# A change to a kernel

A Trainium2 kernel in raw Bass. Each change is traced through the code before it is run; then its result is given, and at the end why.

## The inputs

The reference program's inputs, by name, type and shape:

~~~text
x: float32 [32, 100, 128]
ctx_1024: float32 [32, 1444, 128]
mask_BxS2_bf1: bool [32, 1444]
g_xattn: float32 [2]
g_ffn: float32 [2]
L0_xattn_Wq1: float32 [128, 128]
L0_xattn_Wk1: float32 [128, 128]
L0_xattn_Wv1: float32 [128, 128]
L0_xattn_Wq2: float32 [128, 128]
L0_xattn_Wk2: float32 [128, 128]
L0_xattn_Wv2: float32 [128, 128]
L0_xattn_fc1_w: float32 [128, 128]
L0_xattn_fc1_b: float32 [128]
L0_xattn_fc2_w: float32 [128, 128]
L0_xattn_fc2_b: float32 [128]
L0_xattn_ln1_g: float32 [128]
L0_xattn_ln1_b: float32 [128]
L0_xattn_ln2_g: float32 [128]
L0_xattn_ln2_b: float32 [128]
L0_xattn_ln3_g: float32 [128]
L0_xattn_ln3_b: float32 [128]
L0_ffn_w_gate: float32 [512, 128]
L0_ffn_w_up: float32 [512, 128]
L0_ffn_w_down: float32 [128, 512]
L1_xattn_Wq: float32 [128, 128]
L1_xattn_bq: float32 [128]
L1_xattn_Wk: float32 [128, 128]
L1_xattn_bk: float32 [128]
L1_xattn_Wv: float32 [128, 128]
L1_xattn_bv: float32 [128]
L1_xattn_Wo: float32 [128, 128]
L1_xattn_bo: float32 [128]
L1_ffn_Wq: float32 [128, 128]
L1_ffn_bq: float32 [128]
L1_ffn_Wk: float32 [128, 128]
L1_ffn_bk: float32 [128]
L1_ffn_Wv: float32 [128, 128]
L1_ffn_bv: float32 [128]
L1_ffn_Wo: float32 [128, 128]
L1_ffn_bo: float32 [128]
L1_ffn_gW: float32 [128, 8]
L1_ffn_gb: float32 [8]
L1_ffn_W1: float32 [8, 128, 256]
L1_ffn_b1: float32 [8, 256]
L1_ffn_W2: float32 [8, 256, 128]
L1_ffn_b2: float32 [8, 128]
L1_ffn_ln1_g: float32 [128]
L1_ffn_ln1_b: float32 [128]
L1_ffn_ln2_g: float32 [128]
L1_ffn_ln2_b: float32 [128]
~~~

## The kernel

This version passes the check below. Parts that the changes do not touch are left out, as marked.

~~~python
from contextlib import ExitStack
import concourse.bass as bass
from concourse import mybir
F32 = mybir.dt.float32
F32R = mybir.dt.float32r
BF16 = mybir.dt.bfloat16
U8 = mybir.dt.uint8
U32 = mybir.dt.uint32
ALU = mybir.AluOpType
ACT = mybir.ActivationFunctionType
AX = mybir.AxisListType
D = 128
T = 100
S = 1444
BATCH = 32
GROUP = 4
GROUPS = BATCH // GROUP
TG = GROUP * T
HEADS, HD = 16, 8
HG = 4
HQ = HEADS * T
KT = -(-S // D)
REST = S - (KT - 1) * D
CHUNK = 482
SPAD = 3 * CHUNK
PADK = KT * D
CHUNKS = [(c * CHUNK, min(CHUNK, S - c * CHUNK)) for c in range(3)]
QCH = -(-HQ // D)
PAIRED = 2 * 2 * T
INNER = 512
# ... lines 31 to 33 left out
DK_SCALE = float(HD) ** -0.5
# ... lines 35 to 39 left out
PAIRS_ROW = 4
# ... lines 41 to 47 left out
A_NORMS, A_TURNS, UNITS = 6, 5, BATCH // GROUP
# ... lines 49 to 76 left out
att_free att_ready b_chain b_cleared consts_loaded ht_loaded kh_ready kl_ready m_turn_psum mx_ready nm_ready
ones_ready pen_ready0 pen_stored pt_ready pv_done q_ready qbd_ready qexp_ready quotient_ready rd_ready ring_drained
ring_filled setup_chain st_psum v_cleared v_drained v_filled wsum_psum wsum_ready
""".split()
C_SIGNALS = """
attx_psum back_psum big_loaded c_chain c_cleared fe_ready fk_psum fk_ready fo_psum fpT_psum fpT_ready fq_psum
# ... lines 83 to 92 left out
def build(nc, x, ctxn, ctxt, mask, wpack, cpack, rpack, kpack, w1, w2, b2, wgu, out):
    with ExitStack() as ctx:
        def sb(name, shape, dt=F32):
            return ctx.enter_context(nc.sbuf_tensor(name, shape, dt))
        def dram(name, shape):
            return nc.dram_tensor(name, shape, F32, kind="Internal").ap()
        def places(name, count):
            return [ctx.enter_context(nc.semaphore(f"{name}{p}")) for p in range(count)]
        t = Shared()
        t.sem = {n: ctx.enter_context(nc.semaphore(n)) for n in SIGNALS}
        t.ct_loaded, t.ks_loaded = places("ct_loaded", 2), places("ks_loaded", 2)
        t.att_stored = places("att_stored", GROUP)
        t.qrow_loaded, t.mask_loaded = places("qrow_loaded", 2), places("mask_loaded", 2)
        t.psum = ctx.enter_context(nc.psum_tensor("psum", [D, 8, 512], F32))
        pen_dram = dram("pen_scratch", [BATCH, S])
        x1 = dram("x1_scratch", [T, BATCH, D])
        gates = dram("gates_scratch", [UNITS, EXPERTS * TG])
        h3t = dram("h3t_scratch", [D, BATCH * T])
        att = dram("att_scratch", [D, BATCH * PAIRED])
        t.W = sb("W", [D, WPACK])
        t.C = sb("C", [D, CPACK])
        t.R = sb("R", [T, RPACK])
        t.K = sb("K", [D, KPACK])
        t.B2 = sb("B2", [EXPERTS, D])
        t.M12 = sb("M12", [D, 2 * D])
        t.wq_int = sb("wq_int", [D, 3 * INNER], BF16)
        t.wscale = sb("wscale", [D, 12])
        t.tanhs = sb("tanhs", [T, 4])
        t.ones = sb("ones", [D, D])
        t.cut_row = sb("cut_row", [1, D], BF16)
        t.xbq = sb("xbq", [D, 8])
        t.carrier = sb("carrier", [1, 1])
        t.ident = t.K[:, K_ID:K_ID + D]
        t.mask16 = t.K[:, K_M16:K_M16 + HEADS]
        def w(name):
            return t.W[:, WCOL[name]:WCOL[name] + D]
        def col(name):
            return t.C[:, CCOL[name]:CCOL[name] + 1]
        def row(name):
            return t.R[:, RROW[name]:RROW[name] + D].unsqueeze(1).to_broadcast([T, GROUP, D])
        def bank(b, rows=D, cols=512, at=0):
            return t.psum[0:rows, b, at:at + cols]
        def tok_bank(b):
            return t.psum[0:T, b, :].rearrange("p (j d) -> p j d", j=GROUP)
        def ts_(j, n=T):
            return slice(j * n, (j + 1) * n)
        def linker(dve, chain):
            state = {"n": 0, "base": 0}
            def link(ins, plain=False):
                state["n"] += 1
                ins.then_inc(chain, 1)
                dve.wait_ge(chain, state["base"] + state["n"])
                if plain:
                    nc.vector.memset(t.carrier[:, :], 0.0)
            return link, state
# ... lines 148 to 154 stand in the diff
        sem, wscale = t.sem, t.wscale
        WRAW = ctx.enter_context(nc.sbuf_tensor("WRAW", [D, 3 * INNER], F32))
        WTMP = ctx.enter_context(nc.sbuf_tensor("WTMP", [D, 3 * INNER], F32))
        MB = ctx.enter_context(nc.sbuf_tensor("MB0", [BATCH, S], U8))
        PEN = ctx.enter_context(nc.sbuf_tensor("PEN", [BATCH, S], F32))
        PENR = ctx.enter_context(nc.sbuf_tensor("PENR", [BATCH, S], F32R))
        any_key = ctx.enter_context(nc.sbuf_tensor("any_key", [BATCH, 1], F32))
        block = ctx.enter_context(nc.Block())
        @block.sync
        def _(sp):
            for dst, src in ((WRAW, wgu), (MB, mask), (t.W, wpack), (t.C, cpack), (t.K, kpack),
                             (t.R, rpack.partition_broadcast(T)), (t.B2, b2)):
                sp.dma_start(dst[:, :], src).then_inc(sem["consts_loaded"], 16)
            sp.wait_ge(sem["pen_ready0"], 1)
            sp.dma_start(pen_dram, PENR[:, :].bitcast(F32)).then_inc(sem["pen_stored"], 16)
            sp.wait_ge(sem["pen_stored"], 16)
        @block.gpsimd
        def _(pool):
            nc.gpsimd.memset(t.cut_row[:, :], -CUT)
            nc.gpsimd.memset(t.ones[:, :], 1.0).then_inc(sem["ones_ready"], 1)
        @block.scalar
        def _(act):
            act.wait_ge(sem["consts_loaded"], 112)
            nc.scalar.activation(t.tanhs[:, :], t.R[:, RTANH:RTANH + 4], ACT.Tanh)
            nc.scalar.mul(t.xbq[:, 0:1], t.col("xq"), DK_SCALE)
            nc.scalar.mul(t.xbq[:, 1:2], t.col("fq"), DK_SCALE)
            nc.scalar.mul(t.xbq[:, 2:6], t.C[:, CSTACK:CSTACK + 4], DK_SCALE)
            for n in range(2):
                act.wait_ge(sem["m_turn_psum"], n + 1)
                nc.scalar.copy(t.M12[:, t.ts_(n, D)], t.bank(n, D, D))
        @block.tensor
        def _(pe):
            mm = nc.tensor.matmul
            pe.wait_ge(sem["consts_loaded"], 112)
            for n, (a, b) in enumerate((("q1T", "k1T"), ("q2T", "k2T"))):
                mm(t.bank(n, D, D), t.w(a), t.w(b), start=True, stop=True).then_inc(sem["m_turn_psum"], 1)
# ... lines 191 to 214 left out
def stage_a(nc, t, x, ctxn, ctxt, x1, h3t):
    with ExitStack() as ctx:
        def sb(name, shape, dt=F32):
            return ctx.enter_context(nc.sbuf_tensor("a_" + name, shape, dt))
        psum, K, wscale, tanhs, ident = t.psum, t.K, t.wscale, t.tanhs, t.ident
        w, col, row, bank, tok_bank = t.w, t.col, t.row, t.bank, t.tok_bank
        def places(name, count):
            return [nc.alloc_semaphore(name=f"{name}{p}") for p in range(count)]
        ours = nc.snapshot_sems()
        sem = {n: nc.alloc_semaphore(name=n) for n in A_SIGNALS}
        ct_loaded, cn_loaded, x_loaded = places("a_ct_loaded", 3), places("a_cn_loaded", 3), places("a_x_loaded", UNITS)
        var, rstd_ready, shifted, normed = (places(n, A_NORMS) for n in ("a_var", "a_rstd", "a_shifted", "a_normed"))
        turned, tokT = places("a_turned", A_TURNS), places("a_tokT", A_TURNS)
        x1_stored, h3t_stored = places("x1_stored", 4), places("h3t_stored", 2)
        XIN = sb("XIN", [T, UNITS, GROUP, D])
# ... lines 230 to 233 left out
        P = sb("P", [D, 2 * SPAD + 2 * KT * T])
# ... lines 235 to 267 left out
        VS = P[0:T, 2 * TG:2 * TG + 2 * INNER].rearrange("p (m j d) -> p m j d", m=2, j=GROUP)
# ... lines 269 to 291 left out
        def _(sp):
            def load_keys(m):
                sp.dma_start(CT[:, m % 3, 0:S], ctxt[m]).then_inc(ct_loaded[m % 3], 16)
            def load_values(m):
                sp.dma_start(CN[:, m % 3, 0:KT - 1, :],
                             ctxn[m][0:(KT - 1) * D, :].rearrange("(k p) d -> p k d", p=D)).then_inc(cn_loaded[m % 3], 16)
                sp.dma_start(CN[0:REST, m % 3, KT - 1, :], ctxn[m][(KT - 1) * D:S, :]).then_inc(cn_loaded[m % 3], 16)
            for u in range(UNITS):
                sp.dma_start(XIN[:, u, :, :], x[:, u * GROUP:(u + 1) * GROUP, :]).then_inc(x_loaded[u], 16)
# ... lines 301 to 313 left out
            for u in range(UNITS + 1):
                if u < UNITS:
                    sp.wait_ge(sem["a_out_ready"], u + 1)
                    sp.dma_start(x1[:, u * GROUP:(u + 1) * GROUP, :], XIN[:, u, :, :]).then_inc(x1_stored[u % 4], 16)
                if u:
                    sp.wait_ge(sem["hout_ready"], u)
                    sp.dma_start(h3t[:, (u - 1) * TG:u * TG], HOUT[:, (u - 1) % 2, :]).then_inc(h3t_stored[(u - 1) % 2], 16)
# ... lines 321 to 325 left out
        def _(pool):
            pl = nc.gpsimd
            pl.memset(half[:, :], -0.5)
            pl.memset(CT[:, :, S:SPAD], 0.0)
# ... lines 330 to 374 left out
        def _(act):
# ... lines 376 to 400 left out
            def rotated1(u):
# ... lines 402 to 404 left out
                nc.scalar.copy(VS[:, u % 2, :, :], tok_bank(2)).then_inc(sem["v1_ready"], 1)
# ... lines 406 to 408 left out
            ticks(((normalise(1, lambda u: U[:, u % 2], lambda u: Y[:, u]), 3),
                   (normalise(0, lambda u: XIN[:, u], lambda u: H[:, u % 3]), 0),
# ... lines 411 to 444 left out
            def front_middle(s):
                if due(s, 4) is not None:
                    rectify(s, due(s, 4))
                if due(s, 9) is not None:
                    normalise(4, lambda u: XIN[:, u], lambda u: Y[:, u])(due(s, 9))
# ... lines 450 to 497 left out
            for tick in range(UNITS + 3):
# ... lines 499 to 508 left out
                at(normalise(5, lambda u: XIN[:, u], lambda u: U5[:, u % 2]), 3)
# ... lines 510 to 522 left out
        def _(pe):
# ... lines 524 to 564 left out
            def weigh1(u):
# ... lines 566 to 569 left out
                for j in range(GROUP):
                    last = mm(bank(6, T, D, j * D), E1T[:, u % 2, t.ts_(j)], VS[:, u % 2, j, :], start=True, stop=True)
# ... lines 572 to 740 left out
        def _(dve):
# ... lines 742 to 758 left out
            def enter(u):
                dve.wait_ge(x_loaded[u], 16)
                moments(0, u, XIN[:, u])
# ... lines 762 to 815 left out
            def outcome(s, u):
                dve.wait_ge(sem["y3_ready"], u + 1)
                link(v.scalar_tensor_tensor(out=XIN[:, u, :, :], in0=Y3[:, u % 2, :, :], scalar=tanhs[:, 0:1], in1=XIN[:, u, :, :],
                                            op0=ALU.mult, op1=ALU.add))
                moments(4, u, XIN[:, u])
# ... lines 821 to 869 left out
            def leave(u):
                dve.wait_ge(sem["down_psum"], (u + 1) * GROUP)
                for j in range(GROUP):
                    last = v.scalar_tensor_tensor(out=XIN[:, u, j, :], in0=tok_bank(2)[:, j, :], scalar=sm[:, u % 2, 11, j:j + 1],
                                                  in1=XIN[:, u, j, :], op0=ALU.mult, op1=ALU.add)
                last.then_inc(sem["a_out_ready"], 1)
                dve.wait_ge(sem["a_out_ready"], u + 1)
                moments(5, u, XIN[:, u])
# ... lines 878 to 899 left out
            half = 1 if p < 2 else 0
            c, tile = divmod(used[half], TILES_ROW)
            used[half] += 1
            mains.append((half, tile, c, kt, p))
    assert used == [3 * TILES_ROW] * 2
    return mains
MAINS = main_maxima()
EARLY = sum(kt > 8 for _, _, _, kt, _ in MAINS)
def max_tile(i):
    if i < len(MAINS):
        return MAINS[i][0:3]
    return None, 2 * TILES_ROW, i - len(MAINS)
def ring_jobs(g, j, last):
    nxt = not last or j + 1 < GROUP
    after = not last or j + 2 < GROUP
    jobs = [((g, j + 1, "result", 0), PHASES * 1 + 4)]
    for i, (_, _, _, kt, p) in enumerate(MAINS):
        if i < EARLY and after:
            jobs.append(((g, j + 2, "max", i), PHASES * kt + p))
        if i >= EARLY and nxt:
            jobs.append(((g, j + 1, "max", i), PHASES * kt + p))
    if not last:
        jobs += [((g + 1, 0, "query", r), PHASES * kt + 4) for r, kt in QUERY_SLOTS[j]]
    if nxt:
        jobs += [((g, j + 1, "value", r), PHASES * (r + 2) + 4) for r in range(3)]
        jobs += [((g, j + 1, "max", len(MAINS) + c), PHASES * (c + 5) + 4) for c in range(3)]
        jobs.append(((g, j + 1, "turn", 0), PHASES * 8 + 4))
    if after:
        jobs += [((g, j + 2, "key", r), PHASES * (r + 6) + 4) for r in range(3)]
    return sorted(jobs, key=lambda job: job[1])
def first_ring_jobs():
    jobs = [(0, 0, "query", r) for r in range(Q_JOBS)] + [(0, 0, "key", r) for r in range(3)]
    for i in range(MAXES):
        jobs.append((0, 0, "max", i))
        if i % 12 == 3 and i < len(MAINS):
            jobs.append((0, 0, "value", i // 12))
# ... lines 936 to 942 stand in the diff
        sem, psum, K, W, xbq = t.sem, t.psum, t.K, t.W, t.xbq
        w, col, bank, ts_ = t.w, t.col, t.bank, t.ts_
        HT = sb("HT", [D, TG])
        QT = sb("QT", [D, 2, TG])
        QF = sb("QF", [D, TG])
        QH = sb("QH", [D, TG], F32R)
        QR = sb("QR", [D, 2, PAIRS_ROW, TG], F32R)
        CT = sb("CT", [D, 2, SPAD])
        V = sb("V", [D, 2, KT, 8, 32])
        MB = sb("MB", [D, 2, S], U8)
        KF = sb("KF", [D, SPAD])
        KH = sb("KH", [D, 2, S], F32R)
        KL = sb("KL", [D, S], F32R)
        KS = sb("KS", [D, 2, PAIRS_ROW, PADK], F32R)
        QBD = sb("QBD", [D, 2, 8 * T], F32R)
        QBL = sb("QBL", [D, 2, 2 * LEFT], F32R)
        QS = sb("QS", [D, 2, 8 * T], F32R)
        PT = sb("PT", [D, 2, HG, TG])
        OD = sb("OD", [D, PAIRED])
        RD = sb("RD", [D, PAIRED // 2])
        AO = sb("AO", [D, GROUP, PAIRED])
        part_max = sb("part_max", [D, QCH, 3])
        mx = sb("mx", [D, 16])
        NMH = sb("NMH", [QCH, D], F32R)
        NML = sb("NML", [QCH, D], F32R)
        def wait(engine, semaphore, value):
            if not (isinstance(value, int) and value <= 0):
                engine.wait_ge(semaphore, value)
        order = first_ring_jobs()
        starts = {}
        for g in range(GROUPS):
            for j in range(GROUP):
                starts[g, j] = len(order)
                order += [job for job, _ in ring_jobs(g, j, g == GROUPS - 1)]
        END = len(order)
# ... lines 978 to 993 left out
        def _(sp):
            def load_ct(g, j):
                sp.dma_start(CT[:, j % 2, 0:S], ctxt[g * GROUP + j]).then_inc(t.ct_loaded[j % 2], 16)
            def load_mask(g, j):
                sp.dma_start(MB[:, j % 2, :], mask[g * GROUP + j].partition_broadcast(D)).then_inc(t.mask_loaded[j % 2], 16)
            def load_ht(g):
                sp.dma_start(HT[:, :], h3t[:, bass.ds(g * TG, TG)]).then_inc(sem["ht_loaded"], 16)
            def stack_keys(g, j):
                n = g * GROUP + j
                sp.wait_ge(sem["kl_ready"], n + 1)
                for r, part in enumerate((KH[:, j % 2, :], KH[:, j % 2, :], KL[:, :])):
                    sp.dma_start(KS[r:D:4, j % 2, :, 0:S].bitcast(F32), part.bitcast(F32)).then_inc(t.ks_loaded[j % 2], 16)
                sp.dma_start(KS[PEN_ROW:PEN_ROW + ROW + 1:ROW, j % 2, :, 0:S].bitcast(F32),
                             pen_dram[n].unsqueeze(0).unsqueeze(1).to_broadcast([2, PAIRS_ROW, S]))\
                    .then_inc(t.ks_loaded[j % 2], 16)
            def stack_maxima(g, j):
                sp.wait_ge(sem["nm_ready"], g * GROUP + (j + 1))
                for r, part in enumerate((NMH, NML)):
                    rows = slice(MAX_ROW + 4 * r, MAX_ROW + 4 * r + ROW + 1, ROW)
                    sp.dma_start(QS[rows, j % 2, 0:TILES_ROW * D].bitcast(F32),
                                 part[0:2 * TILES_ROW, :].bitcast(F32)).then_inc(t.qrow_loaded[j % 2], 16)
                    sp.dma_start(QS[rows, j % 2, TILES_ROW * D:].bitcast(F32),
                                 part[2 * TILES_ROW:QCH, 0:2 * LEFT].bitcast(F32)).then_inc(t.qrow_loaded[j % 2], 16)
            def store(g, j):
                sp.dma_start(att[:, bass.ds((g * GROUP + j) * PAIRED, PAIRED)], AO[:, j % GROUP, :]).then_inc(t.att_stored[j % GROUP], 16)
            def slots(g, first, last):
                for j in range(GROUP):
                    if not last or j + 1 < GROUP:
                        if not first or j:
                            sp.wait_ge(sem["att_ready"], g * GROUP + j)
                            store(g, j - 1)
                        stack_maxima(g, j + 1)
                    if not last or j + 3 < GROUP:
                        load_ct(g, j + 3)
                        load_mask(g, j + 3)
                    if j == GROUP - 1 and g + 2 < GROUPS:
                        load_ht(g + 2)
                    if not last or j + 2 < GROUP:
                        stack_keys(g, j + 2)
            load_ht(0)
# ... lines 1034 to 1051 stand in the diff
            for j in range(GROUP):
                sp.wait_ge(t.att_stored[j], 16 * GROUPS)
        @block.gpsimd
        def _(pool):
            pl = nc.gpsimd
            pl.memset(part_max[:, :, :], 0.0)
            pl.memset(KS[:, :, :, S:].bitcast(F32), 0.0)
            pl.memset(mx[:, :], 0.0).then_inc(sem["b_cleared"], 1)
            def spread_tiles(g, j):
                n = g * GROUP + j
                q = ts_(j % GROUP)
                pool.wait_ge(sem["q_ready"], g + (j // GROUP + 1))
                wait(pool, sem["mx_ready"], n - 1)
                pl.tensor_tensor(QBD[:, j % 2, :].rearrange("p (h q) -> p h q", h=8),
                                 QT[:, (n // GROUP) % 2, q].unsqueeze(1).to_broadcast([D, 8, T]),
                                 K[:, K_M8:K_M8 + 8].unsqueeze(2).to_broadcast([D, 8, T]), ALU.mult)
                pl.tensor_tensor(QBL[:, j % 2, :].rearrange("p (b q) -> p b q", b=2),
                                 QT[:, (n // GROUP) % 2, (j % GROUP + 1) * T - LEFT:(j % GROUP + 1) * T].unsqueeze(1).to_broadcast([D, 2, LEFT]),
                                 K[:, K_ML:K_ML + 2].unsqueeze(2).to_broadcast([D, 2, LEFT]), ALU.mult)\
                    .then_inc(sem["qbd_ready"], 1)
            def spread_stacks(g, j):
                n = g * GROUP + j
                q = ts_(j % GROUP)
                wait(pool, sem["st_psum"], (n - 1) * 2 * KT)
                pl.tensor_tensor(QS[:, j % 2, :].rearrange("p (s h q) -> p s h q", s=PAIRS_ROW, h=2),
                                 QR[:, (n // GROUP) % 2, :, q].bitcast(F32).unsqueeze(2).to_broadcast([D, PAIRS_ROW, 2, T]),
                                 K[:, K_M2:K_M2 + 2].unsqueeze(1).unsqueeze(3).to_broadcast([D, PAIRS_ROW, 2, T]),
                                 ALU.mult).then_inc(sem["qexp_ready"], 1)
            def low_keys(g, j):
                n = g * GROUP + j
                pool.wait_ge(sem["kh_ready"], 3 * (n + 1))
                wait(pool, t.ks_loaded[(j + 1) % 2], (2 * g + (j - 1) // 2 + 1) * 16 * KS_DMAS)
                wait(pool, sem["st_psum"], (n - 1) * 2 * KT)
                pl.tensor_tensor(KL[:, :], KF[:, 0:S], KH[:, j % 2, :].bitcast(F32), ALU.subtract).then_inc(sem["kl_ready"], 1)
            def divide(g, j):
                n = g * GROUP + j
                q = (j - 1) % GROUP
                pool.wait_ge(sem["rd_ready"], n + 1)
                wait(pool, t.att_stored[q], (g + (j - 1) // GROUP) * 16)
                pl.tensor_tensor(AO[:, q, :].rearrange("p (b c t) -> p b c t", b=2, c=2),
                                 OD[:, :].rearrange("p (b c t) -> p b c t", b=2, c=2),
                                 RD[:, :].rearrange("p (b t) -> p b t", b=2).unsqueeze(2).to_broadcast([D, 2, 2, T]),
                                 ALU.mult).then_inc(sem["quotient_ready"], 1)
                pool.wait_ge(sem["quotient_ready"], n)
                both = AO[:, q, :].rearrange("p (b c) -> p b c", b=2)
                bias = t.C[:, CCOL["xv0"]:CCOL["xv0"] + 2].unsqueeze(2).to_broadcast([D, 2, 2 * T])
                pl.tensor_tensor(both, both, bias, ALU.add).then_inc(sem["att_ready"], 1)
            pl.memset(V[:, :, 0:KT - 1, :, 16:32], 1.0)
# ... lines 1100 to 1105 stand in the diff
            spread_tiles(0, 1)
            spread_stacks(0, 1)
            pl.memset(KS[:, 1, :, 0:S].bitcast(F32), 1.0).then_inc(sem["b_cleared"], 1)
            low_keys(0, 1)
            def slots(g, first, last):
                for j in range(GROUP):
                    if not first or j:
                        divide(g, j)
                    if not last or j + 2 < GROUP:
                        spread_tiles(g, j + 2)
                        low_keys(g, j + 2)
                        spread_stacks(g, j + 2)
            slots(0, True, False)
            for g in range(1, GROUPS - 1):
                slots(g, False, False)
            slots(GROUPS - 1, False, True)
            divide(GROUPS - 1, GROUP)
        @block.scalar
        def _(act):
            def high_keys(at, ahead, g, j, c):
                n = g * GROUP + j
                at_, size = CHUNKS[c]
                act.wait_ge(sem["ring_drained"], drained_by(at, ahead) + 1)
                wait(act, t.ks_loaded[j % 2], (2 * g + j // 2) * 16 * KS_DMAS)
                nc.scalar.copy(KH[:, j % 2, at_:at_ + size], KF[:, at_:at_ + size]).then_inc(sem["kh_ready"], 1)
            def value(at, ahead, g, j, i):
                act.wait_ge(sem["v_filled"], values_by(at, ahead) + 1)
                b = RING[at % len(RING)]
                rows_ = V[:, j % 2, :, :, :].rearrange("p k g c -> p (k g) c")
                if i < 2:
                    nc.scalar.copy(rows_[:, 32 * i:32 * i + 32, 0:16],
                                   bank(b).rearrange("p (g c) -> p g c", c=16)).then_inc(sem["v_drained"], 1)
                else:
                    nc.scalar.copy(rows_[:, 64:88, 0:16], bank(b, D, 3 * D).rearrange("p (g c) -> p g c", c=16))
                    nc.scalar.copy(rows_[0:REST, 88:96, 0:16],
                                   bank(b, REST, D, 3 * D).rearrange("p (g c) -> p g c", c=16)).then_inc(sem["v_drained"], 1)
            def gather(n):
                act.wait_ge(sem["pv_done"], n * KT)
                wait(act, sem["att_ready"], n - 1)
                nc.scalar.copy(OD[:, :], bank(6, D, PAIRED)).then_inc(sem["att_free"], 1)
            def exponent(n, kt, a):
                act.wait_ge(sem["st_psum"], n * 2 * KT + (2 * kt + a + 1))
# ... lines 1148 to 1169 left out
            act.wait_ge(sem["v_cleared"], 2)
# ... lines 1171 to 1180 left out
        def _(pe):
            mm = nc.tensor.matmul
            pe.wait_ge(sem["b_cleared"], 2)
# ... lines 1184 to 1234 left out
            def score_piece(g, j, kt, p):
# ... lines 1236 to 1244 left out
                for s in (2 * a, 2 * a + 1):
                    m = mm(bank(p, D, 2 * T, (s % 2) * 2 * T), KS[rows, j % 2, s, kt * D:(kt + 1) * D],
# ... lines 1247 to 1254 left out
                    pe.wait_ge(sem["v_drained"], 3 * (n + 1))
                for b in range(2):
                    for r in range(4):
                        m = mm(psum[32 * r:32 * r + 32, 6, b * 2 * T:(b + 1) * 2 * T], V[:, j % 2, kt, 4 * b + r, :],
                               PT[:, kt % 2, 2 * b + r // 2, (r % 2) * 2 * T:(r % 2 + 1) * 2 * T],
                               start=(kt == 0 and b == 0), stop=(kt == KT - 1), tile_position=(0, 32 * r),
                               skip_group_check=True)
                m.then_inc(sem["pv_done"], 1)
            def slots(g, first, last):
                for j in range(GROUP):
                    jobs = ring_jobs(g, j, last)
                    def some(k):
                        for i, (what, where) in enumerate(jobs):
                            if where == k:
                                job(*place(g, j, i), *what)
                    for kt in range(KT):
                        ahead = (j, kt + 1) if kt + 1 < KT else (j + 1, 0)
                        for p in range(4):
                            some(PHASES * kt + p)
                            if not last or ahead[0] < GROUP:
                                score_piece(g, *ahead, p)
                        some(PHASES * kt + 4)
                        weigh(g, j, kt)
            for i, what in enumerate(first_ring_jobs()):
                job(i, 0, *what)
            pe.wait_ge(sem["v_cleared"], 2)
            for p in range(4):
                score_piece(0, 0, 0, p)
            slots(0, True, False)
            for g in range(1, GROUPS - 1):
                slots(g, False, False)
            slots(GROUPS - 1, False, True)
            job(END, 0, GROUPS - 1, GROUP + 1, "result", 0)
        @block.vector
        def _(dve):
            v = nc.vector
# ... lines 1291 to 1297 stand in the diff
                p = j % 2
                b = RING[at % len(RING)]
                drained = sem["ring_drained"]
                done = drained_by(at, ahead) + 1
                dve.wait_ge(sem["ring_filled"], done)
                if kind == "query" and i < 3:
                    if i == 0:
                        wait(dve, sem["qexp_ready"], n - GROUP)
                    c, size = Q_PARTS[i]
                    ts(QT[:, g % 2, c:c + size], bank(b, D, size), DK_SCALE, xbq[:, 0:1], ALU.mult, ALU.add)\
                        .then_inc(drained, 1)
                elif kind == "query":
                    s = i - 3
                    ts(QF[:, :], bank(b, D, TG), DK_SCALE, xbq[:, 2 + s:3 + s], ALU.mult, ALU.add)\
                        .then_inc(drained, 1)
                    dve.wait_ge(drained, done)
                    link(v.tensor_copy(QH[:, :], QF[:, :]))
                    m = v.scalar_tensor_tensor(out=QR[:, g % 2, s, :], in0=QH[:, :].bitcast(F32), scalar=K[:, K_NEG1:K_NEG1 + 1],
                                               in1=QF[:, :], op0=ALU.mult, op1=ALU.add)
                    if s == PAIRS_ROW - 1:
                        m.then_inc(sem["q_ready"], 1)
                        dve.wait_ge(sem["q_ready"], g + (j // GROUP + 1))
                    else:
                        link(m)
                elif kind == "key":
                    if i == 0:
                        dve.wait_ge(t.mask_loaded[p], (2 * g + (j // 2 + 1)) * 16)
                        wait(dve, sem["kl_ready"], n)
                    c, size = CHUNKS[i]
                    v.scalar_tensor_tensor(out=KF[:, c:c + size], in0=bank(b, D, size), scalar=col("xk"),
                                           in1=MB[:, p, c:c + size], op0=ALU.add, op1=ALU.mult).then_inc(drained, 1)
                elif kind == "result":
                    wait(dve, sem["att_ready"], n - 2)
                    v.reciprocal(RD[:, :], bank(b, D, PAIRED // 2)).then_inc(drained, 1)
                    dve.wait_ge(drained, done)
                    v.memset(t.carrier[:, :], 0.0).then_inc(sem["rd_ready"], 1)
# ... lines 1334 to 1341 left out
                else:
                    wait(dve, t.qrow_loaded[1 - p], (2 * g + (j - 1) // 2 + 1) * 64)
                    dve.wait_ge(sem["qexp_ready"], n + 1)
                    link(v.tensor_copy(NMH[:, :], bank(b, QCH, D)))
                    v.tensor_tensor(NML[:, :], bank(b, QCH, D), NMH[:, :].bitcast(F32), ALU.subtract)\
                        .then_inc(sem["nm_ready"], 1)
                    dve.wait_ge(sem["nm_ready"], n + 1)
                    v.memset(t.carrier[:, :], 0.0).then_inc(drained, 1)
            def slots(g, first, last):
                for j in range(GROUP):
                    for i, (what, _) in enumerate(ring_jobs(g, j, last)):
                        if what[2] != "value":
                            drain(*place(g, j, i), *what)
            for i, what in enumerate(first_ring_jobs()):
                if what[2] != "value":
                    drain(i, 0, *what)
            first_links = state["n"]
            state["n"], state["base"] = 0, first_links
            slots(0, True, False)
            assert state["n"] == B_LINKS, state["n"]
            for g in range(1, GROUPS - 1):
                state["n"] = 0
                state["base"] = g * B_LINKS + first_links
                slots(g, False, False)
            state["n"] = 0
            state["base"] = (GROUPS - 1) * B_LINKS + first_links
            slots(GROUPS - 1, False, True)
            drain(END, 0, GROUPS - 1, GROUP + 1, "result", 0)
def stage_c(nc, t, x1, att, gates, w1, w2, out):
    with ExitStack() as ctx:
        def sb(name, shape, dt=F32):
            return ctx.enter_context(nc.sbuf_tensor("c_" + name, shape, dt))
        def places(name, count):
            return [ctx.enter_context(nc.semaphore(f"{name}{p}")) for p in range(count)]
        psum, K, tanhs, ident = t.psum, t.K, t.tanhs, t.ident
        w, col, row, bank, tok_bank = t.w, t.col, t.row, t.bank, t.tok_bank
# ... lines 1378 to 1386 stand in the diff
        H = sb("H", [T, 3, GROUP, D])
        HT = sb("HT", [D, TG])
        OT = sb("OT", [D, TG])
        FQ = sb("FQ", [D, 2, TG])
        FK = sb("FK", [D, 2, TG])
        KBD = sb("KBD", [D, 2, GROUP, TG])
        VS = sb("VS", [T, 2, GROUP, HEADS, 32])
        P = sb("P", [T, 2, HQ // 2])
        PT = sb("PT", [T, 2, 2, TG])
        OS = sb("OS", [D, TG])
        U = sb("U", [T, 2, GROUP, D])
        U2 = sb("U2", [T, 2, GROUP, D])
        U3 = sb("U3", [T, 2, GROUP, D])
        OUT = sb("OUT", [T, 2, GROUP, D])
        HE = sb("HE", [D, 2, 2, TG])
        WT = sb("WT", [EXPERTS, 2, TG])
        G = (sb("G", [D, EXPERTS, TG])[:, :, :], KBD[:, :, :, :].rearrange("p a j k -> p (a j) k"))
        YF = sb("YF", [D, TG])
        W1 = sb("W1", [D, FT * D])
        W2 = sb("W2", [D, FT * D])
        rows = sb("rows", [T, 3, D])
        peak = sb("peak", [T, 2, 8])
        inv = sb("inv", [T, 2, HEADS])
        gt = sb("gt", [T, UNITS, 7, GROUP * EXPERTS])
        gi = sb("gi", [T, 2, GROUP * EXPERTS], U32)
        sm = sb("sm", [T, 2, 2, GROUP])
        stats_ = sb("stats", [T, C_NORMS, 2, GROUP, 6])
        mv = sb("mv", [T, C_NORMS, 2, GROUP, 2])
        ve = sb("ve", [T, C_NORMS, 2, GROUP])
        rs = sb("rs", [T, C_NORMS, 2, GROUP])
        nb = sb("nb", [T, C_NORMS, 2, GROUP])
        half = sb("half", [T, GROUP])
        LAST = UNITS - 1
        SLOTS = 2 * GROUP
        PIECES = UNITS * SLOTS
        block = ctx.enter_context(nc.Block())
        def wide(r):
# ... lines 1424 to 1444 stand in the diff
                             gt[:, u, 6, :],
                             allow_slow_non_contiguous=True).then_inc(sem["w_stored"], 16)
                sp.wait_ge(sem["w_stored"], 16 * (u + 1))
                if u == 1:
                    sp.wait_ge(sem["fs_psum"], PIECES)
                if u >= 2:
                    sp.wait_ge(sem["moe_g_ready"], 2 * EXPERTS * (u - 1))
                    sp.wait_ge(sem["yT_psum"], u - 1)
                sp.dma_start(G[u % 2].rearrange("p e k -> p (e k)"), gates[u].partition_broadcast(D)).then_inc(g_loaded[u % 2], 16)
                sp.dma_start(WT[:, u % 2, :], gates[u].rearrange("(e k) -> e k", e=EXPERTS)).then_inc(g_loaded[u % 2], 16)
            def store(u):
                sp.wait_ge(sem["out_ready"], u + 1)
                sp.dma_start(out[:, u * GROUP:(u + 1) * GROUP, :], OUT[:, u % 2, :, :]).then_inc(stored[u % 2], 16)
            for u in range(UNITS):
                spread_gates(u)
                if u >= 3:
                    store(u - 3)
            for u in range(UNITS - 3, UNITS):
                store(u)
            for place in range(2):
                sp.wait_ge(stored[place], 16 * UNITS // 2)
        @block.gpsimd
# ... lines 1467 to 1474 stand in the diff
            def bias_in(u):
                pool.wait_ge(loaded[u % 2], 16 * (HEADS + 1) * (u // 2 + 1))
                pl.tensor_tensor(XIN[:, u % 2, :, :], XIN[:, u % 2, :, :], wide(0), ALU.add).then_inc(sem["xin_ready"], 1)
            def bias_middle(u):
                pool.wait_ge(turned[0], u + 1)
                pl.tensor_tensor(H[:, u % 3, :, :], H[:, u % 3, :, :], row("fbo"), ALU.add).then_inc(sem["hb_ready"], 1)
            def bias_out(u):
                pool.wait_ge(normed[0], u + 1)
                pl.tensor_tensor(X[:, u, :, :], X[:, u, :, :], wide(2), ALU.add).then_inc(sem["xb_ready"], 1)
            def spread(u):
                pool.wait_ge(sem["fk_ready"], u + 1)
                if u >= 2:
                    pool.wait_ge(sem["fs_psum"], (u - 1) * SLOTS)
                for j in range(GROUP):
                    pl.tensor_tensor(KBD[:, u % 2, j, :].rearrange("p (h k) -> p h k", h=4),
                                     FK[:, u % 2, t.ts_(j)].unsqueeze(1).to_broadcast([D, 4, T]),
                                     K[:, K_M4:K_M4 + 4].unsqueeze(2).to_broadcast([D, 4, T]), ALU.mult).then_inc(sem["kbd_ready"], 1)
            def gain(u):
                pool.wait_ge(normed[1], u + 1)
                pl.tensor_tensor(Y[:, u, :, :], Y[:, u, :, :], row("fln1g"), ALU.mult).then_inc(sem["y_scaled"], 1)
                pool.wait_ge(sem["y_scaled"], u + 1)
                pl.tensor_tensor(Y[:, u, :, :], Y[:, u, :, :], row("fln1b"), ALU.add).then_inc(sem["y_ready"], 1)
            def leave(u):
                pool.wait_ge(normed[2], u + 1)
                pl.tensor_tensor(OUT[:, u % 2, :, :], OUT[:, u % 2, :, :], wide(1), ALU.mult).then_inc(sem["out_scaled"], 1)
                pool.wait_ge(sem["out_scaled"], u + 1)
                pool.wait_ge(sem["xb_ready"], u + 1)
# ... lines 1502 to 1507 stand in the diff
            bias_out(0)
            for b in range(UNITS):
                if b < LAST:
                    rstd(0, b + 1)
                if b:
                    rstd(1, b - 1)
                if b < LAST:
                    spread(b + 1)
                if b:
                    gain(b - 1)
                if b < LAST:
                    bias_middle(b + 1)
                    bias_out(b + 1)
                if b + 2 < UNITS:
                    bias_in(b + 2)
            rstd(1, LAST)
            gain(LAST)
            for u in range(UNITS):
                rstd(2, u)
                leave(u)
        @block.scalar
        def _(act):
            def normalise(k, u, src, dst):
                p = u % 2
                act.wait_ge(shifted[k], u + 1)
                for j in range(GROUP):
                    last = nc.scalar.activation(dst[:, j, :], src[:, j, :], ACT.Identity, scale=rs[:, k, p, j:j + 1],
                                                bias=nb[:, k, p, j:j + 1])
                last.then_inc(normed[k], 1)
            def enter(u):
                if u >= 3:
                    act.wait_ge(sem["r_used"], u - 2)
                normalise(0, u, X[:, u], H[:, u % 3])
            def turned0(u):
                act.wait_ge(turned[0], u + 1)
# ... lines 1543 to 1556 left out
            def values(u):
# ... lines 1558 to 1560 left out
                nc.scalar.copy(VS[:, u % 2, :, :, :].rearrange("p j a d -> p (j a) d")[:, :, 0:HD],
                               bank(7, T).rearrange("p (a d) -> p a d", d=HD)).then_inc(sem["fv_ready"], 1)
# ... lines 1563 to 1600 left out
            def leave(u):
                if u >= 2:
                    act.wait_ge(stored[u % 2], 16 * (u // 2))
# ... lines 1604 to 1658 left out
        def _(pe):
# ... lines 1660 to 1668 left out
            def attended(u):
                pe.wait_ge(loaded[u % 2], 16 * (HEADS + 1) * (u // 2 + 1))
# ... lines 1671 to 1675 left out
                for j in range(GROUP):
                    m = mm(bank(7, T, D, j * D), AIN[:, u % 2, t.ts_(j)], w("xo"), start=True, stop=True)
# ... lines 1678 to 1716 left out
            def weigh(k):
# ... lines 1718 to 1723 left out
                for a in range(8):
                    r, q = a % 4, 2 * c + a // 4
                    x_ = mm(psum[32 * r:32 * r + 32, 6, q * T:(q + 1) * T], VS[:, u % 2, j, 8 * c + a, :],
# ... lines 1727 to 1796 left out
            def expert(n):
# ... lines 1798 to 1807 left out
                if e == EXPERTS - 1:
                    pe.wait_ge(g_loaded[u % 2], 32 * (u // 2 + 1))
# ... lines 1810 to 1867 left out
        def _(dve):
# ... lines 1869 to 1873 left out
            ts(rows[:, 2, :], t.R[:, RROW["fln2b"]:RROW["fln2b"] + D], tanhs[:, 3:4], None, ALU.mult).then_inc(sem["c_cleared"], 1)
# ... lines 1875 to 1888 left out
            def enter(u):
                dve.wait_ge(sem["attx_psum"], u + 1)
                dve.wait_ge(sem["xin_ready"], u + 1)
                v.scalar_tensor_tensor(out=X[:, u, :, :], in0=tok_bank(7), scalar=tanhs[:, 1:2], in1=XIN[:, u % 2, :, :],
# ... lines 1893 to 1906 left out
            def divide(m):
# ... lines 1908 to 1911 left out
                fo = bank(7, T).rearrange("p (h d) -> p h d", h=HEADS)
                link(v.reciprocal(inv[:, m % 2, :], fo[:, :, HD]))
                v.tensor_tensor(U[:, u % 2, j, :].rearrange("p (h d) -> p h d", h=HEADS), fo[:, :, 0:HD],
                                inv[:, m % 2, :].unsqueeze(2).to_broadcast([T, HEADS, HD]), ALU.mult).then_inc(sem["fu_ready"], 1)
# ... lines 1916 to 1957 left out
            def weigh_hidden(n):
                u, e = divmod(n, EXPERTS)
                if e == 0:
                    dve.wait_ge(g_loaded[u % 2], 32 * (u // 2 + 1))
# ... lines 1962 to 2026 left out
def kernel(**inputs):
# ... lines 2028 to 2039 left out
    paired_bv = a["L1_xattn_bv"].reshape(2, 4, 2, HD)
    bv = np.zeros((2, 4, 4, HD), f)
    bv[:, :, 0:2] = paired_bv
    r = np.arange(ROW)
    row_dims = np.concatenate([ROW * b + 2 * HD * (r % 4) + r // 4 for b in range(2)])
# ... lines 2045 to 2047 left out
    for s in range(PAIRS_ROW):
        stack, bias = np.zeros((D, D), f), np.zeros(D, f)
        for b in range(2):
            dims = slice(ROW * b + 2 * HD * s, ROW * b + 2 * HD * (s + 1))
# ... lines 2052 to 2069 left out
    kpack[:, K_M16:K_M16 + HEADS] = p[:, None] // HD == np.arange(HEADS)[None]
    head = row_dims // HD
# ... lines 2072 to 2074 left out
    kpack[:, K_M2:K_M2 + 2] = ((row % 4 < 3)[:, None] & (row[:, None] // 4 // HD == np.arange(2)[None])) | (row == PEN_ROW)[:, None]
# ... lines 2076 to 2078 left out
    for c in range(2):
        here = (p // HD % 4 == 1) if c else (p // HD % 4 != 1)
        kpack[:, K_SEL + c * D:K_SEL + (c + 1) * D] = (p[:, None] % 32 == 16) & (p[:, None] // 32 == p[None] // 32) & here[None]
    kpack[:, K_M4:K_M4 + 4] = p[:, None] // HD % 4 == np.arange(4)[None]
    kpack[:, K_IOTA:K_IOTA + EXPERTS] = np.arange(EXPERTS)
    arrays = {
        "x": a["x"].transpose(1, 0, 2), "ctxn": a["ctx_1024"], "ctxt": a["ctx_1024"].transpose(0, 2, 1),
        "mask": a["mask_BxS2_bf1"].view(np.uint8), "wpack": wpack, "cpack": cpack, "rpack": rpack, "kpack": kpack,
# ... lines 2087 to 2102 left out
~~~

## The check

Each version is built for the chip and then run in the instruction-level simulator with its race detector on. The run must end, and the outputs must be finite and agree with the reference within bounds. A version can fail by a data race, a semaphore race, a deadlock, NaN or inf, wrong values, a read of memory that it has not written, or a refusal by the build. The simulator fills memory that was never written with NaN and refuses most reads of bytes that still belong to an earlier tile.

## Change 1, to the kernel above

~~~diff
--- before.py
+++ after.py
@@ -148,7 +148,10 @@
         t.w, t.col, t.row, t.bank, t.tok_bank, t.ts_, t.linker = w, col, row, bank, tok_bank, ts_, linker
         setup(nc, t, mask, wpack, cpack, rpack, kpack, b2, wgu, pen_dram)
         stage_a(nc, t, x, ctxn, ctxt, x1, h3t)
-        stage_b(nc, t, ctxt, mask, pen_dram, h3t, att)
+        t.AIN = sb("AIN", [D, 2, TG])
+        t.XIN = sb("XIN", [T, 2, GROUP, D])
+        t.entered = places("c_loaded", 2)
+        stage_b(nc, t, ctxt, mask, pen_dram, h3t, att, x1)
         stage_c(nc, t, x1, att, gates, w1, w2, out)
 def setup(nc, t, mask, wpack, cpack, rpack, kpack, b2, wgu, pen_dram):
     with ExitStack() as ctx:
@@ -936,7 +939,14 @@
     jobs.append((0, 0, "turn", 0))
     jobs += [(0, 1, "key", r) for r in range(3)]
     return jobs + [(0, 1, "max", i) for i in range(EARLY)]
-def stage_b(nc, t, ctxt, mask, pen_dram, h3t, att):
+def load_entry(sp, t, att, x1, u):
+    for h in range(HEADS):
+        b, r, c = h // 8, h // 2 % 4, h % 2
+        sp.dma_start(t.AIN[HD * h:HD * h + HD, u % 2, :].rearrange("p (j k) -> p j k", j=GROUP),
+                     att[32 * r + HD * c:32 * r + HD * c + HD, :].rearrange("p (m b c k) -> p m b c k", b=2, c=2, k=T)
+                     [:, u * GROUP:(u + 1) * GROUP, b, c, :]).then_inc(t.entered[u % 2], 16)
+    sp.dma_start(t.XIN[:, u % 2, :, :], x1[:, u * GROUP:(u + 1) * GROUP, :]).then_inc(t.entered[u % 2], 16)
+def stage_b(nc, t, ctxt, mask, pen_dram, h3t, att, x1):
     with ExitStack() as ctx:
         def sb(name, shape, dt=F32):
             return ctx.enter_context(nc.sbuf_tensor("b_" + name, shape, dt))
@@ -1034,18 +1044,22 @@
             for j in range(2):
                 load_ct(0, j)
                 load_mask(0, j)
-            sp.wait_ge(sem["b_cleared"], 2)
+            sp.wait_ge(sem["b_cleared"], 3)
             stack_keys(0, 0)
             stack_maxima(0, 0)
             load_ht(1)
             load_ct(0, 2)
             load_mask(0, 2)
-            sp.wait_ge(sem["b_cleared"], 3)
+            sp.wait_ge(sem["b_cleared"], 4)
             stack_keys(0, 1)
             slots(0, True, False)
             for g in range(1, GROUPS - 1):
                 slots(g, False, False)
             slots(GROUPS - 1, False, True)
+            for j in range(GROUP):
+                sp.wait_ge(t.att_stored[j], 32)
+            load_entry(sp, t, att, x1, 0)
+            load_entry(sp, t, att, x1, 1)
             for j in (GROUP - 2, GROUP - 1):
                 sp.wait_ge(sem["att_ready"], (GROUPS - 1) * GROUP + j + 1)
                 store(GROUPS - 1, j)
@@ -1100,6 +1114,7 @@
             pl.memset(V[:, :, KT - 1, :, :], 0.0).then_inc(sem["v_cleared"], 1)
             pool.wait_ge(sem["v_cleared"], 1)
             pl.memset(V[0:REST, :, KT - 1, :, 16:32], 1.0).then_inc(sem["v_cleared"], 1)
+            pl.memset(KS[:, 0, :, 0:S].bitcast(F32), 1.0).then_inc(sem["b_cleared"], 1)
             spread_tiles(0, 0)
             spread_stacks(0, 0)
             low_keys(0, 0)
@@ -1291,7 +1306,7 @@
             link, state = t.linker(dve, sem["b_chain"])
             ts = v.tensor_scalar
             v.memset(OD[:, :], 1.0)
-            v.memset(KS[:, 0, :, 0:S].bitcast(F32), 1.0).then_inc(sem["b_cleared"], 1)
+            v.memset(t.carrier[:, :], 0.0).then_inc(sem["b_cleared"], 1)
             dve.wait_ge(sem["b_cleared"], 2)
             def drain(at, ahead, g, j, kind, i):
                 n = g * GROUP + j
@@ -1378,9 +1393,8 @@
         sem = {n: ctx.enter_context(nc.semaphore(n)) for n in C_SIGNALS}
         var, rstd_ready, shifted, normed = (places(n, C_NORMS) for n in ("c_var", "c_rstd", "c_shifted", "c_normed"))
         turned, tokT = places("c_turned", C_TURNS), places("c_tokT", C_TURNS)
-        loaded, stored, g_loaded = places("c_loaded", 2), places("c_stored", 2), places("c_g_loaded", 2)
-        XIN = sb("XIN", [T, 2, GROUP, D])
-        AIN = sb("AIN", [D, 2, TG])
+        loaded, stored, g_loaded = t.entered, places("c_stored", 2), places("c_g_loaded", 2)
+        XIN, AIN = t.XIN, t.AIN
         X = sb("X", [T, UNITS, GROUP, D])
         Y = sb("Y", [T, UNITS, GROUP, D])
         YT = sb("YT", [D, UNITS, TG])
@@ -1424,21 +1438,12 @@
             return rows[:, r, :].unsqueeze(1).to_broadcast([T, GROUP, D])
         @block.sync
         def _(sp):
-            def load(u):
-                for h in range(HEADS):
-                    b, r, c = h // 8, h // 2 % 4, h % 2
-                    sp.dma_start(AIN[HD * h:HD * h + HD, u % 2, :].rearrange("p (j k) -> p j k", j=GROUP),
-                                 att[32 * r + HD * c:32 * r + HD * c + HD, :].rearrange("p (m b c k) -> p m b c k", b=2, c=2, k=T)
-                                 [:, u * GROUP:(u + 1) * GROUP, b, c, :]).then_inc(loaded[u % 2], 16)
-                sp.dma_start(XIN[:, u % 2, :, :], x1[:, u * GROUP:(u + 1) * GROUP, :]).then_inc(loaded[u % 2], 16)
-            load(0)
-            load(1)
             sp.dma_start(W1[:, :], w1).then_inc(sem["big_loaded"], 16)
             sp.dma_start(W2[:, :], w2).then_inc(sem["big_loaded"], 16)
             for u in range(2, UNITS):
                 sp.wait_ge(sem["attx_psum"], u - 1)
                 sp.wait_ge(sem["x_ready"], u - 1)
-                load(u)
+                load_entry(sp, t, att, x1, u)
             def spread_gates(u):
                 sp.wait_ge(sem["w_ready"], u + 1)
                 sp.dma_start(gates[u].rearrange("(c k) -> k c", k=T),
@@ -1467,8 +1472,7 @@
         def _(pool):
             pl = nc.gpsimd
             pl.memset(half[:, :], -0.5)
-            pl.memset(VS[:, :, :, :, HD:], 1.0).then_inc(sem["c_cleared"], 1)
-            pool.wait_ge(sem["c_cleared"], 2)
+            pool.wait_ge(sem["c_cleared"], 1)
             def rstd(k, u):
                 pool.wait_ge(var[k], u + 1)
                 pl.tensor_tensor(rs[:, k, u % 2, :], ve[:, k, u % 2, :], half[:, :], ALU.pow).then_inc(rstd_ready[k], 1)
@@ -1502,6 +1506,7 @@
                 pl.tensor_tensor(OUT[:, u % 2, :, :], OUT[:, u % 2, :, :], X[:, u, :, :], ALU.add).then_inc(sem["out_ready"], 1)
             bias_in(0)
             rstd(0, 0)
+            pl.memset(VS[:, :, :, :, HD:], 1.0)
             bias_in(1)
             spread(0)
             bias_middle(0)
~~~

### Trace

1. The diff, hunk by hunk.
- The kernel body allocates `t.AIN`, `t.XIN` and `t.entered` (two semaphores) after stage A. `stage_b` gains `x1`.
- `load_entry` is stage C's `load` moved to module level: 16 DMAs from `att` and one from `x1`.
- Stage B SP: the `b_cleared` waits go from 2 and 3 to 3 and 4. New waits on `att_stored[j]` at 32, then entry loads 0 and 1.
- Stage B Pool: a new memset of `KS[:, 0, :, 0:S]` that increments `b_cleared`.
- Stage B Vector: the same memset is removed, and a `carrier` memset carries its increment.
- Stage C: `loaded`, `XIN`, `AIN` become aliases. `load(0)` and `load(1)` are gone, and `load_entry` serves u from 2.
- Stage C Pool: the `VS` memset moves after `rstd(0, 0)` and loses its increment. The `c_cleared` wait goes from 2 to 1.

2. Entry loads against the `att` stores. `load_entry(0)` reads m = 0..3 and `load_entry(1)` reads m = 4..7, that is groups 0 and 1. Each `att_stored[j]` gains 16 per group, so 32 means groups 0 and 1. Could two stores in flight on one semaphore fill the count early? `divide` does `wait(pool, t.att_stored[q], (g + (j - 1) // GROUP) * 16)` before rewriting AO, and `store` waits for `att_ready`. The store of group 2 is thus issued only after the first 32 arrived. The stores still open are of group 7 (m = 28..31), in other columns.

3. Entry semaphores. Each unit adds 17 × 16 = 272. Stage C waits `16 * (HEADS + 1) * (u // 2 + 1)` = 272 for u = 0 and 1, then 544. `load_entry(2)` is issued after `attx_psum` 1 and `x_ready` 1, which follow use of slot 0. AIN and XIN are allocated outside stage B, so its buffers never overlap them. Whether stage A's last lines settle `x1` is in left-out lines; `x1_stored` is dedicated to that.

4. Space in stage B. The additions are 2·400·4 + 2·512·4 = 3200 + 4096 = 7296 bytes. The printed stage B tensors come to about 168 KB, KS alone being 49152. WPACK, CPACK, RPACK and KPACK are left out, so the total cannot be formed. It remains a modest risk.

5. Stage C, `half`. Pool writes `half`, and `rstd` reads it. Previously `c_cleared` 2 included an increment by a later Pool memset. Now `c_cleared` 1 comes from Vector's `ts(rows...)` alone, so is the read ordered? `bias_in(0)` follows `half` on Pool and increments `xin_ready`. Vector's `enter` has `dve.wait_ge(sem["xin_ready"], u + 1)`. Its moments lead to `var[0]`, for which `rstd(0, 0)` waits. Each Q7 core takes its share of instructions in order, so `bias_in(0)` complete on all cores implies `half` complete. This path closes the read.

6. Stage C, VS ones. The memset has no increment. PE reads all 32 columns in `weigh`. `spread(0)` follows it on Pool and increments `kbd_ready`; the scores need KBD, and `weigh` needs their exponentials. By the same core order, the ones have landed. The ACT copy writes `[:, :, 0:HD]`, disjoint from `HD:`. It may run at the same time, but no byte is shared. The PE waits themselves lie in left-out lines. `rows` is still covered by `c_cleared` 1; no printed line waits for 2.

7. Stage B, contents of KS. Pool now writes KS slot 0 before `spread_tiles(0, 0)`. `stack_keys(0, 0)` must come after it. SP waits for 3. The increments are: Pool `mx` (a), Vector `carrier` (b), Pool KS slot 0 (c), Pool KS slot 1 (d). Can d take the place of b in the 3? Pool reaches d after `spread_tiles(0, 0)`, which waits for `q_ready` 1, and Vector raises that after b. So SP's 3 is a, b, c, and 4 is all. The memset itself waits only for `v_cleared`, so no cycle arises.

8. The waits for 2 did not change: `dve.wait_ge(sem["b_cleared"], 2)` and `pe.wait_ge(sem["b_cleared"], 2)`. Before the change, the increments were a, b and then d, with d behind `q_ready`, itself behind Vector's wait. So 2 could only mean a and b. Now c stands behind Pool's own memsets and `v_cleared` 1, which Pool raises itself. Does anything order c after b? Between `mx` and the new memset, Pool has the V memsets and `pool.wait_ge(sem["v_cleared"], 1)`. None involves Vector. If Vector is late, Pool gives a and c, and PE passes with b missing. If Vector is early, a and b meet the wait. Two different sets of increments from unordered engines can meet the same value.

9. Does data depend on it? Under either set, a is present, because Pool's c follows a. So `part_max`, the KS tails and `mx` are cleared for Vector and PE. The OD memset on Vector precedes b and might be missed by PE at that wait, but PE reads OD in its `result` jobs, after its waits for Vector's drains. No wrong value or memory race follows. What remains is the semaphore ambiguity itself: c is ordered neither after b nor after the two waits for 2.

10. In time, b follows a [128, 400] memset on Vector, while c follows V (24 KB per partition) and KS on Pool, so b very likely comes first. That is timing, not an order. The Trainium skill does not say how a checker treats such a case.

11. Weighing. The `att` reads, `half` and VS are closed by their chains. Space is open but unprovable. The first fault met, at the head of stage B, would be the wait for `b_cleared` 2, which a+b or a+c can meet. The memory order survives, so a checker that only follows the bytes would let it through. With the semaphore checked too, the forecast is a semaphore race.

Verdict before the run: it fails with a semaphore race (chance of passing: 36 in 100).

### Result

The version failed with a semaphore race.

~~~text
SemaphoreRace: Pool (I-6397) increments semaphore 103:b_cleared from 2 to 3 and is not ordered after DVE (I-20620)'s wait for it >= 2, which can be met by DVE (I-20618) (incremented it to 2) and also by this update: on hardware the wait may pass after either.
~~~

## Trying a fix

Step 8 found it: I-6397 is Pool's new memset of KS slot 0, raising `b_cleared` from 2 to 3. I-20620 is Vector's wait for 2, and I-20618 its `carrier` memset. Pool needs a wait for both earlier increments, which also covers PE's wait for 2.

~~~diff
--- before.py
+++ after.py
@@ -1115,4 +1115,5 @@
             pool.wait_ge(sem["v_cleared"], 1)
             pl.memset(V[0:REST, :, KT - 1, :, 16:32], 1.0).then_inc(sem["v_cleared"], 1)
+            pool.wait_ge(sem["b_cleared"], 2)
             pl.memset(KS[:, 0, :, 0:S].bitcast(F32), 1.0).then_inc(sem["b_cleared"], 1)
             spread_tiles(0, 0)
~~~

Before Pool's KS slot 0 increment only the `mx` and `carrier` increments can make 2, so the new wait orders the third after both, for Vector's and PE's waits alike. Neither waits for Pool's later work, so no cycle arises. SP's 3 and 4 keep their meaning. The remaining risk is a fault hidden behind this one: the entry loads beside stage B's last stores, or stage C's `VS` memset without its own increment. Chance of passing: 82 in 100.

The patched version passed the check.

The run confirms that the added wait removes the race; the patched version was not run on a chip. The patch cures the fault and keeps the whole change. It gives up the overlap of Pool's KS slot 0 memset with Vector's `OD` memset. Another place, untested: drop the new increment and restore SP's waits to 2 and 3, since `low_keys(0, 0)` raises `kl_ready` behind that memset.

## Why change 1 failed

An increment that a wait did not count is safe when it is ordered after the wait, or after the increments that the wait counted. Before the change, the KS slot 1 increment stood behind `spread_tiles(0, 0)` and its `q_ready` wait, and so behind Vector's wait for 2. The new increment came ahead of that protection. On a chip the wait for 2 could pass with `carrier`'s increment missing, but on the printed lines no data depends on which pair of increments meets it, as step 9 found. Part of the PE code is left out, and no chip run shows this.

The trace in hindsight. The forecast was right. Step 8 decided it by asking whether anything orders the new Pool increment after Vector's; step 7 had already cleared the last one through `q_ready`.

Step 2 is false in "The stores still open are of group 7 (m = 28..31)". SP has waited for `att_ready` 30, so m = 26 to 29 may be open, and m = 30 and 31 are stored only after the entry loads. All lie outside m = 0 to 7, so its conclusion holds.

The patched version passes with the same allocations and stage C edits, which settles the doubts of steps 3 to 6 for the build and simulator. Steps 3, 4, 5 and 6 rested partly on left-out lines.

To carry over. When an increment of a shared semaphore is added or moved earlier on one engine, recheck every `wait_ge` that is not meant to count it: if the increment could also meet that wait in place of one that it counts, it must be ordered after that wait, or after the increments that the wait counts.
